# A change to a kernel

A Trainium2 kernel in raw Bass. Each change is traced through the code before it is run; then its result is given, and at the end why.

## The inputs

From the reference program:

~~~python
kernel_name = 'mk_decoder_preln_d2_seqx_r8_8fcdd1'
~~~

The reference program's inputs, by name, type and shape:

~~~text
x: float32 [2, 256, 512]
ctx_4096: float32 [2, 512, 512]
L0_xattn_x1_scale: float32 [1]
L0_xattn_x1_zp: float32 [1]
L0_xattn_x2_scale: float32 [1]
L0_xattn_x2_zp: float32 [1]
L0_ffn_w_gate: float32 [1376, 512]
L0_ffn_w_up: float32 [1376, 512]
L0_ffn_w_down: float32 [512, 1376]
L1_attn_freqs_cos: float32 [1, 64]
L1_attn_freqs_sin: float32 [1, 64]
L1_attn_wq: float32 [4096, 512]
L1_attn_wk: float32 [1024, 512]
L1_attn_wv: float32 [1024, 512]
L1_attn_wo: float32 [512, 4096]
L1_attn_k_cache: float32 [128, 32, 8, 128]
L1_attn_v_cache: float32 [128, 32, 8, 128]
L1_attn_block_idx: int32 [16]
L1_xattn_Wq: float32 [1536, 512]
L1_xattn_Wk: float32 [384, 512]
L1_xattn_Wv: float32 [384, 512]
L1_xattn_Wo: float32 [512, 1536]
L1_ffn_gate_w: float32 [512, 8]
L1_ffn_expert_w: float32 [8, 512, 512]
~~~

## The kernel

This version passes the check below. Parts that the changes do not touch are left out, as marked.

~~~python
from contextlib import ExitStack
import numpy as np
import concourse.bass as bass
from concourse import mybir
F32, BF16, U32, I32 = mybir.dt.float32, mybir.dt.bfloat16, mybir.dt.uint32, mybir.dt.int32
U16 = mybir.dt.uint16
F8, FR = mybir.dt.float8e4, mybir.dt.float32r
ALU, ACT, AX = mybir.AluOpType, mybir.ActivationFunctionType, mybir.AxisListType
P = 128
B, S, D = 2, 256, 512
TOK = B * S
RT = TOK // P
KT = D // P
CTX = 512
TOPK = int(np.log(D))
LAGS = TOPK - 1
HALF = D // 2 + 1
MX = 32
INTER = 1376
IT = -(-INTER // P)
IP = IT * P
ROUND = 1.5 * 2.0 ** 23
EXPONENT = 0x7F800000
EXPONENT16 = 0x7F80
TINY = 2.0 ** -100
# ... lines 26 to 30 left out
KK = KEYS // P
# ... lines 32 to 49 left out
FIRST_TILES = (("k", 0), ("q", 0), ("q", 1), ("k", 1), ("q", 2), ("q", 3), ("k", 2), ("k", 3))
# ... lines 51 to 53 left out
def decoder_kernel(nc, x, ctx, ctx_t, qscale, wgu, wd, dft, idft, nyq, freqs, wq1, wk1, wv1, wo1,
                   kcache, vcache, block_idx, wq2, wk2, wv2, wo2, gate_w, expert_w, out):
    es = ExitStack()
    with es:
# ... lines 58 to 61 left out
        X = sb("X", [P, RT, D])
        h_base = nc.sbuf_base
        H = sb("H", [P, RT, D])
# ... lines 65 to 68 left out
        identf = sb("identf", [P, P])
# ... lines 70 to 73 left out
        stats = sb("stats", [P, RT, 6])
        mean_var = sb("mean_var", [P, RT, 2])
        neg_mean = sb("neg_mean", [P, RT])
        parts2 = sb("parts2", [P, RT, D // 64])
        var_eps = sb("var_eps", [P, RT])
        rstd = sb("rstd", [P, RT])
# ... lines 80 to 83 left out
        dzs = sb("dzs", [P, 2])
        dconst = sb("dconst", [P, 1])
        rowsum = sb("rowsum", [P, RT])
# ... lines 87 to 97 left out
        blkinv = sb("blkinv", [P, IP // MX])
        blkscale = sb("blkscale", [P, IP // MX])
# ... lines 100 to 129 left out
        KNH = parts_at("KNH", base2 + 16384, 2048).rearrange("p (g t) -> p g t", g=KV1)
# ... lines 131 to 138 left out
        G = [at(offset, LAGS * D).rearrange("p (i f) -> p i f", i=LAGS) for offset in (23808, 38144, 0, 11520)]
        DG = [at(34048, 1024), at(21760, 512)]
        KC = at(0, 4096).rearrange("p (b g t) -> p b g t", b=NSEL, g=KV1)
        KN = at(16384, 2048).rearrange("p (g t) -> p g t", g=KV1)
# ... lines 143 to 157 left out
        idle = EV0[:, 0, CTX // P:KK, :].rearrange("p k c -> p (k c)")
# ... lines 159 to 179 left out
        HQ = at(65536, 2048, BF16).rearrange("p (r f) -> p r f", r=RT)
        IQT = at(69632, IP, BF16).rearrange("p (k t) -> p k t", k=IT)
        H8 = at(72448, D, F8)
        HQ_COPY = at(42240, 2048, BF16).rearrange("p (r f) -> p r f", r=RT)
        WGU = at(106688, KT * 2 * IP, BF16).rearrange("p (k c) -> p k c", k=KT)
        WD = at(106688 + KT * 2 * IP * 2, IT * D, BF16).rearrange("p (k o) -> p k o", k=IT)
        WQ = at(86016, 2048).rearrange("p (j k c) -> p j k c", j=GH, k=KT)
        WO = at(94208, 2048).rearrange("p (j o) -> p j o", j=GH)
        QTH = parts_at("QTH", base + 102400, 2048).rearrange("p (j t) -> p j t", j=GH)
# ... lines 189 to 207 left out
        QT = at(133120, 2048).rearrange("p (j t) -> p j t", j=GH)
        KCL = parts_at("KCL", base, 4096).rearrange("p (b g t) -> p b g t", b=NSEL, g=KV1)
        KNL = parts_at("KNL", base + 16384, 2048).rearrange("p (g t) -> p g t", g=KV1)
# ... lines 211 to 213 left out
        QTL = parts_at("QTL", base + 133120, 2048).rearrange("p (j t) -> p j t", j=GH)
        HTL = parts_at("HTL", h_base, 2048).rearrange("p (k t) -> p k t", k=KT)
        OTL = parts_at("OTL", ht_base, 2048).rearrange("p (j t) -> p j t", j=GH)
        PS = es.enter_context(nc.psum_tensor("PS", [P, 8, 512], F32))
        def bank(n):
            return PS[:, n, :]
# ... lines 220 to 228 left out
        names = """x_in qs_in dft_in freqs_in gw_in bidx_in ctxn_in ctxt_in ew_in wx_in0 wx_in1 wx_in2 wx_in3 kc_in vc_in
            wq_rounded cn_scaled cn_clipped
            vn_out0 vn_out1 vr_in v_hi v_ready pt_hi w2_in w2_hi w2_ready
            ek_in spilled kch_ready kcl_ready w_hi w_ready ht_hi ht_lo q_raw q_hi ot_hi exw_hi exw_ready
            wkv_in wk_in wo_in exw_in0 exw_in1 h2_out out_done
# ... lines 234 to 240 stand in the diff
            ot_half ot_half_hi ot_half_ev q_moved ot_moved q_psum q_cos q_ready vn_psum vn_ev
            sc_ready nmax_ready exp_done rsum_ready pn_ready pt_psum pt_out1 pt_out0 ot_psum ot_ev
            y_psum y_added
            lg_psum lg_diff lg_exp me_psum me_added""".split()
        s = {n: sem(n) for n in names}
# ... lines 246 to 252 left out
        NCH = IT
        CHUNKS = [2 * D] * NCH + [IP] * (D // P)
        CONTEXT_AT = {0: (0,), 2: (1, 2), 3: (3,), 4: (4,), 5: (5,), 6: (6,), 7: (7,), 13: (8, 9)}
        CONTEXT_LATE = ((10, 11, 12), (13, 14, 15))
# ... lines 257 to 260 left out
        def chunk_blocks(c):
            return (2, D // MX) if c < NCH else (1, IP // MX)
        def interleaved(ap, c):
            t, _ = chunk_blocks(c)
            return ap.rearrange("p (t e b) -> p t e b", t=t, e=MX)
        def tops(c):
            n, (t, _) = CHUNKS[c], chunk_blocks(c)
            half, quarter = (top_scratch[int(c >= NCH)][:, a:b] for a, b in ((0, n // 2), (n // 2, 3 * n // 4)))
            return [ap.rearrange("p (t e b) -> p t e b", t=t, e=MX >> i + 1) for i, ap in enumerate((half, quarter))]
# ... lines 270 to 272 left out
        def repeated(ap, c):
            t, b = chunk_blocks(c)
            return of_blocks(ap, c).unsqueeze(2).broadcast_to([P, t, MX, b])
# ... lines 276 to 295 left out
        def blocks(ap, n):
            return ap.rearrange("p (b e) -> p b e", e=MX)
        def spread(ap, nb):
            return ap[:, 0:nb].unsqueeze(2).broadcast_to([P, nb, MX])
        block = es.enter_context(nc.Block())
        @block.sync
        def _(sp):
            def load_chunk(c):
                if c >= 4:
                    sp.wait_ge(s["wq_rounded"], c - 3)
                dst = weight_chunk(c)
                if c < NCH:
                    src = wgu[c * 2 * P:(c + 1) * 2 * P, :].rearrange("(t p) f -> p t f", p=P)
                    dst = dst.rearrange("p (t f) -> p t f", t=2)
                else:
                    src = wd[(c - NCH) * P:(c - NCH + 1) * P, :]
                sp.dma_start(dst, src).then_inc(s[f"wx_in{c % 4}"], 16)
            load_chunk(0)
            sp.dma_start(X[:], x.rearrange("(r p) f -> p r f", p=P)).then_inc(s["x_in"], 16)
# ... lines 315 to 326 left out
            sp.wait_ge(s["h_ready"], RT)
# ... lines 328 to 330 left out
            for n in range(1, 4):
                load_chunk(n + 1)
                sp.wait_ge(s["cn_used"], n)
# ... lines 334 to 428 left out
            sp.wait_ge(s["b_psum"], RT)
# ... lines 430 to 444 left out
            sp.wait_ge(s["down_used"], RT)
# ... lines 446 to 465 left out
            for r in range(RT):
                sp.wait_ge(s["me_added"], RT * (NEXP - 1) + r + 1)
                sp.dma_start(out[r * P:(r + 1) * P, :], X[:, r, :]).then_inc(s["out_done"], 16)
            sp.wait_ge(s["out_done"], 16 * RT)
        @block.gpsimd
        def _(pool):
            pool.memset(identf[:], 0.0).then_inc(s["pool_chain"], 1)
# ... lines 473 to 485 left out
            def layer_norm(stage, halves=range(2)):
                if stage < 3:
                    pool.wait_ge(s["ln_var"], stage + 1)
                    pool.tensor_tensor(rstd[:], var_eps[:], minus_half[:], ALU.pow).then_inc(s["ln_rstd"], 1)
                    return
                for half in halves:
                    rows = slice(2 * half, 2 * half + 2)
                    pool.wait_ge(s["ln_var"], norm_steps(stage) + half + 1)
                    pool.tensor_tensor(rstd[:, rows], var_eps[:, rows], minus_half[:, rows], ALU.pow)\
                        .then_inc(s["ln_rstd"], 1)
            layer_norm(0)
            def context_quantised(n):
# ... lines 498 to 501 left out
                pool.tensor_scalar(CQ[:, n // 2, (n % 2) * 2:(n % 2) * 2 + 2, :], CN, qconst[:, 0:1], qconst[:, 1:2],
                                   ALU.mult, ALU.add).then_inc(s["cn_used"], 1)
# ... lines 504 to 508 left out
            pool.wait_ge(s["qs_ready"], 1)
# ... lines 510 to 527 left out
            def attention(first, groups, hd):
                def group(g, gg, first_group=False, last=False):
                    for u in range(UNITS):
                        pool.wait_ge(s["rsum_ready"], UNITS * gg + u + 1)
                        pool.tensor_tensor(PR[:, u % 4, :], PR[:, u % 4, :],
                                           rsum[:, u % 4:u % 4 + 1].broadcast_to([P, KEYS]),
                                           ALU.mult).then_inc(s["pn_ready"], 1)
# ... lines 535 to 567 left out
        def _(act):
            def transposed(i):
                c0 = S if i == 1 else 0
                for k in (0, 2):
                    act.wait_ge(s["ht_psum"], KT * i + k + 1)
                    act.activation(HT[:, k, c0:TOK], bank(k)[:, c0:TOK], ACT.Copy).then_inc(s["ht_act"], 1)
                if i:
                    for k in range(KT):
# ... lines 576 to 578 left out
                        act.activation(fr(HTH[:, k, :]), HT[:, k, :], ACT.Copy).then_inc(s["ht_hi"], 1)
            def squared(stage):
                act.wait_ge(s["ln_mean"], stage + 1)
# ... lines 582 to 584 left out
            def weight_hi(raw, hi, heads=1):
                act.activation(fr(hi), raw, ACT.Copy).then_inc(s["w_hi"], heads)
            def context_step(n):
                act.wait_ge(s["ectx_psum"], n + 1)
                b, m = divmod(n, 8)
                if m < 4:
                    o, i = EK0[:, m, b, 0:CTX], bank(6 + n % 2)[0:HD2, :]
                else:
                    o, i = EV0[:, b, m - 4, :], bank(6 + n % 2)[:, 0:KV2 * HD2]
                act.activation(o, i, ACT.Copy).then_inc(s["ectx_ev"], 1)
            def weight_step(w):
# ... lines 596 to 600 left out
                else:
                    d, part = divmod(w - NCH, 2)
                    k0, k1 = (0, 8) if part == 0 else (8, IT)
                    act.activation(WD[:, k0:k1, d * P:(d + 1) * P],
                                   bankb(4 + w % 2)[:, 0:(k1 - k0) * P].rearrange("p (k c) -> p k c", c=P),
                                   ACT.Copy).then_inc(s["wt_ev"], 1)
            def tap_diagonals(r):
                if r == 0:
                    act.wait_ge(s["tapw_ready"], 1)
                    act.wait_ge(s["ident"], 1)
                    act.wait_ge(s["cn_used"], 4)
# ... lines 612 to 616 left out
            def caps(c):
# ... lines 618 to 620 left out
                for cap, sign in zip(block_caps[c % 2], (1.0, -1.0)):
                    act.activation(of_blocks(cap, c), of_blocks(block_top[c % 2], c), ACT.Copy, scale=1.5 * sign)\
# ... lines 623 to 625 left out
            def context_clipped(n):
                act.wait_ge(s["cn_scaled"], n + 1)
                act.activation(CN, CN, ACT.Identity, bias=qconst[:, 2:3]).then_inc(s["act_chain"], 1)
                act.wait_ge(s["act_chain"], 2 * n + 1)
                act.activation(CN, CN, ACT.Relu, bias=qconst[:, 3:4], scale=-1.0).then_inc(s["act_chain"], 1)
                act.wait_ge(s["act_chain"], 2 * n + 2)
                act.activation(CN, CN, ACT.Relu, bias=qconst[:, 4:5], scale=-1.0).then_inc(s["cn_clipped"], 1)
# ... lines 633 to 641 left out
            for c in range(len(CHUNKS)):
# ... lines 643 to 646 left out
                for n in CONTEXT_AT.get(c, ()):
                    context_step(n)
# ... lines 649 to 657 left out
            act.wait_ge(s["dzs_ready"], 1)
            for b in range(B):
                act.wait_ge(s["csum_psum"], b + 1)
                act.activation(CSD[:, b, :], bank(4 + b), ACT.Copy, scale=dzs[:, 0:1]).then_inc(s["csum_used"], 1)
            for n in CONTEXT_LATE[0]:
                context_step(n)
            def quantised_out(r, bk, psum, ready):
                act.wait_ge(s[psum], r + 1)
# ... lines 666 to 677 stand in the diff
                if r >= 2:
                    act.wait_ge(s["sg_free"], r - 1)
                act.activation(SG[r % 2], PS[:, 0:3, :].rearrange("p a n -> p (a n)")[:, 0:IP], ACT.Silu)\
                   .then_inc(s["tanh_ready"], 1)
            def inner_transposed(r, part):
                k0, k1 = ((0, 8), (8, IT))[part]
                act.wait_ge(s["iqt_psum"], 2 * r + part + 1)
                act.activation(IQT[:, k0:k1, :],
                               bankb(6)[:, 0:(k1 - k0) * P].rearrange("p (k c) -> p k c", c=P),
                               ACT.Copy).then_inc(s["iqt_ready"], 1)
# ... lines 688 to 690 left out
            for r in range(1, RT):
                if r == RT - 1:
                    gate_tanh(1)
                quantised_out(r, 6 + r % 2, "hqt_psum", "hqt_ready")
            def new_values_out1(n):
                act.wait_ge(s["vn_psum"], n + 1)
                if n >= 2:
# ... lines 698 to 708 stand in the diff
                if r + 2 < RT:
                    gate_tanh(r + 2)
                elif r == RT - 1:
                    new_values_out1(2)
                inner_transposed(r, 1)
                if r == 0:
                    act.wait_ge(s["spilled"], 32)
                    act.wait_ge(s["kc_in"], 16 * NSEL)
                for b in ((0,), (4,), (8, 12), ())[r]:
# ... lines 718 to 723 stand in the diff
            def rope_cos(n, table):
                act.wait_ge(s["q_psum"], n + 1)
                act.wait_ge(s["q_raw"], n)
                act.activation(QTMP, bank(B_MISC), ACT.Copy, scale=table[:, 0:1]).then_inc(s["q_cos"], 1)
            def first_cos(p):
# ... lines 729 to 731 left out
                act.activation(QTMP, bank(FIRST_BANKS[p]), ACT.Copy,
                               scale=(rope_k if FIRST_TILES[p][0] == "k" else rope_q)[:, 0:1]).then_inc(s["q_cos"], 1)
            def attention(first, groups, rotated, hd, new_values_out, prepare):
                tiles = PK if first else GH
                q_out, q_hi, v_out = (Q_OUT2, Q_HI2, V_OUT2) if first else (Q_OUT, Q_HI, V_OUT)
                def queries_out(G, j):
# ... lines 738 to 740 left out
                    else:
# ... lines 742 to 744 left out
                        act.activation(QT[:, j, :], bank(B_MISC), ACT.Copy,
                                       scale=float(hd) ** -0.5).then_inc(s["q_raw"], heads_done(first, j))
                def queries_hi(G, j):
                    act.wait_ge(s["q_raw"], KPAIRS + GH * G + j + 1)
                    act.activation(fr(QTH[:, j, :]), QT[:, j, :], ACT.Copy).then_inc(s["q_hi"], heads_done(first, j))
                def head_out(G, j):
                    act.wait_ge(s["ot_psum"], GH * G + j + 1)
                    act.activation(fr(OTH[0:hd, j, :]), bank(B_OT)[0:hd, :], ACT.Copy).then_inc(s["ot_hi"], 1)
                def exps(U, slot, pair):
                    act.wait_ge(s["nmax_ready"], U + 1)
                    act.activation(PR[:, slot, :], SC[pair][:, 0:KEYS], ACT.Exp, bias=nmax[:, slot:slot + 1],
                                   accum_out=psum_exp[:, slot:slot + 1]).then_inc(s["exp_done"], 1)
                def group(g, tail, last):
                    for u in range(UNITS):
# ... lines 759 to 766 left out
                        for half in range(2):
                            act.wait_ge(s["pt_psum"], 2 * U + half + 1)
                            act.activation(fr(PTH[:, (u // 4) % 2, 3 * half:3 * half + 3, u % 4 * P:(u % 4 + 1) * P]),
                                           bank(B_PT[half])[:, 0:3 * P].rearrange("p (k c) -> p k c", k=3),
                                           ACT.Copy).then_inc(s["pt_hi"], 1)
# ... lines 772 to 785 left out
                        if not first and u == (2 if tail else 4):
                            act.wait_ge(s["vr_in"], 16 * (g + 1))
                            act.activation(fr(VSH), VS1, ACT.Copy).then_inc(s["v_hi"], 1)
                        if first and u == (3 if tail else 4):
                            for i, (a, b) in enumerate(V2_PIECES):
                                act.wait_ge(s["vr_in"], 16 * KV1 + 48 * (g - KV1) + 16 * 3)
                                act.activation(fr(VH2[:, a:b, :]), VR2[i], ACT.Copy).then_inc(s["v_hi"], 1)
# ... lines 793 to 821 left out
            def second_weights_hi():
# ... lines 823 to 826 left out
                act.activation(fr(WK2H), WK2, ACT.Copy).then_inc(s["w2_hi"], 1)
# ... lines 828 to 830 left out
            for h in range(KV2):
                act.activation(fr(EKH[:, h, :, 0:CTX]), EK[:, h, :, 0:CTX], ACT.Copy).then_inc(s["kch_ready"], 1)
            act.activation(fr(WV2H), WV2, ACT.Copy).then_inc(s["w2_hi"], 1)
            transposed(2)
            for n in range(KV2):
                act.wait_ge(s["vn_psum"], 4 + n + 1)
                act.activation(EK[:, n, :, CTX:KEYS], bank(n)[0:HD2, :].rearrange("p (b t) -> p b t", b=B),
                               ACT.Copy).then_inc(s["vn_ev"], 1)
# ... lines 839 to 846 left out
            def first_experts_hi():
                for e in range(2):
                    act.wait_ge(s[f"exw_in{e}"], 16)
                    act.activation(fr(EXWH[:, e]), EXW[:, e], ACT.Copy).then_inc(s["exw_hi"], 1)
# ... lines 851 to 854 left out
            def expert_hi(i, e):
                act.wait_ge(s[f"exw_in{e}"], 16 * (i + 1))
                act.activation(fr(EXWH[:, e]), EXW[:, e], ACT.Copy).then_inc(s["exw_hi"], 1)
# ... lines 858 to 861 left out
        def _(dve):
            chain = [0]
            def step(ins):
                chain[0] += 1
                ins.then_inc(s["dve_chain"], 1)
                dve.wait_ge(s["dve_chain"], chain[0])
            def layer_norm(stage, first=None, second=None):
                if stage < 3:
                    def summed(out):
                        step(dve.tensor_reduce(parts2[:], parts.rearrange("p r (b e) -> p r b e", e=8),
                                               AX.X, ALU.add))
                        step(dve.tensor_reduce(out, parts2[:], AX.X, ALU.add))
                    for r in range(RT):
                        ins = dve.tensor_reduce(parts[:, r, :], X[:, r, :].rearrange("p (b e) -> p b e", e=8),
                                                AX.X, ALU.add)
                    step(ins)
                    summed(mean_var[:, :, 0])
                    dve.tensor_scalar(neg_mean[:], mean_var[:, :, 0], -1.0 / D, None, ALU.mult)\
                       .then_inc(s["ln_mean"], 1)
                    step(dve.tensor_scalar(mean_var[:, :, 0], mean_var[:, :, 0], 1.0 / D, None, ALU.mult))
                    if first:
                        first()
                    for r in range(RT):
                        dve.wait_ge(s["ln_squared"], RT * stage + r + 1)
                        ins = dve.tensor_reduce(parts[:, r, :], H[:, r, :].rearrange("p (b e) -> p b e", e=8),
                                                AX.X, ALU.add)
                    step(ins)
                    summed(var_eps[:])
                    dve.tensor_scalar(var_eps[:], var_eps[:], 1.0 / D, 1e-5, ALU.mult, ALU.add)\
                       .then_inc(s["ln_var"], 1)
# ... lines 892 to 898 stand in the diff
                        dve.wait_ge(s["ln_rstd"], norm_steps(stage) + r // 2 + 1)
                    dve.tensor_scalar(H[:, r, :], X[:, r, :], mean_var[:, r, 0:1], rstd[:, r:r + 1],
                                      ALU.subtract, ALU.mult).then_inc(s["h_ready"], 1)
            def row_stats(stage, r):
                dve.bn_stats(stats[:, r, :], X[:, r, :]).then_inc(s["ln_stats"], 1)
                if r % 2:
                    dve.wait_ge(s["ln_stats"], RT * (stage - 3) + r + 1)
                    for i in (r - 1, r):
                        ins = dve.bn_aggr(mean_var[:, i, :], stats[:, i, :])
                    step(ins)
                    dve.tensor_scalar(var_eps[:, r - 1:r + 1], mean_var[:, r - 1:r + 1, 1], 1e-5, None, ALU.add)\
                       .then_inc(s["ln_var"], 1)
            def transposed(i):
                c0 = S if i == 1 else 0
# ... lines 913 to 920 left out
            def block_scale(src, nb, down):
                step(dve.tensor_reduce(blkamax[:, 0:nb], src, AX.X, ALU.max, apply_absolute_value=True))
                a = blkamax[:, 0:nb].bitcast(U32)
                step(dve.tensor_scalar(a, a, EXPONENT, None, ALU.bitwise_and))
                step(dve.tensor_scalar(blkscale[:, 0:nb], blkamax[:, 0:nb], TINY, down, ALU.max, ALU.mult))
                step(dve.reciprocal(blkinv[:, 0:nb], blkscale[:, 0:nb]))
            def weight_exponents(c):
                dve.wait_ge(s[f"wx_in{c % 4}"], 16 * (c // 4 + 1))
                halves = weight_chunk(c).bitcast(U16).rearrange("p (n h) -> p n h", h=2)
                dve.tensor_scalar(weight_magic(c).bitcast(U16), halves[:, :, 1], EXPONENT16, None, ALU.bitwise_and)\
                   .then_inc(s["wexp_ready"], 1)
            def weight_shifted(c):
                w = weight_chunk(c)
                dve.wait_ge(s["magic_ready"], c + 1)
                dve.scalar_tensor_tensor(w, weight_magic(c), ROUND / 2, w, ALU.mult, ALU.subtract)\
                   .then_inc(s["wx_shifted"], 1)
            def weight_top(c):
# ... lines 938 to 940 left out
                dve.tensor_reduce(of_blocks(block_top[c % 2], c), tops(c)[1].rearrange("p t e b -> p t b e"),
                                  AX.X, ALU.max).then_inc(s["amax_ready"], 1)
            def weight_halves(c, i):
                src = tops(c)[0] if i else interleaved(weight_magic(c), c)
                n = MX >> i + 1
# ... lines 946 to 949 left out
                dve.tensor_tensor(tops(c)[i], src[:, :, 0:n, :], src[:, :, n:2 * n, :], ALU.max)\
                   .then_inc(s["tops_ready"], 1)
            def weight_rounded(c):
# ... lines 953 to 955 left out
                dve.scalar_tensor_tensor(WQ8[:, c % 2, 0:CHUNKS[c]], weight_magic(c), ROUND / 2, weight_chunk(c),
                                         ALU.mult, ALU.subtract).then_inc(s["wq_rounded"], 1)
            def weight_least(c):
                dve.wait_ge(s["amax_ready"], c + 1)
                dve.tensor_scalar(of_blocks(block_step[c % 2], c), of_blocks(block_top[c % 2], c), 0.25, None, ALU.mult)\
# ... lines 961 to 974 left out
            def weight_step(c, begun=False):
# ... lines 976 to 987 left out
                if ahead:
                    weight_top(c + 1)
                weight_capped(c, 1)
                if ahead:
                    weight_least(c + 1)
# ... lines 993 to 1006 stand in the diff
                else:
                    q8 = q8.rearrange("p (e b) -> p e b", e=MX)
# ... lines 1009 to 1015 stand in the diff
            weight_top(0)
            weight_least(0)
            weight_grid(0)
            dve.wait_ge(s["x_in"], 16)
            layer_norm(0, lambda: weight_shifted(0), lambda: weight_rounded(0))
            dve.wait_ge(s["qs_in"], 16)
            dve.reciprocal(inv_s[:], qs[:].rearrange("p (i c) -> p c i", c=2)[:, 0, :]).then_inc(s["qs_ready"], 1)
            transposed(0)
            def quantised_constants():
                step(dve.tensor_tensor(s12[:], qs[:, 0:1], qs[:, 2:3], ALU.mult))
                step(dve.tensor_scalar(dz[:], qs[:].rearrange("p (i c) -> p c i", c=2)[:, 1, :], -1.0, 128.0,
                                       ALU.mult, ALU.add))
                step(dve.tensor_scalar(dzs[:], dz[:], s12[:, 0:1], None, ALU.mult))
                dve.tensor_scalar(dconst[:], dzs[:, 0:1], dz[:, 1:2], float(D), ALU.mult, ALU.mult)\
                   .then_inc(s["dzs_ready"], 1)
                dve.wait_ge(s["dzs_ready"], 1)
            def rope_constants():
# ... lines 1033 to 1035 left out
                step(dve.tensor_scalar(rope_k[64:128, 1:2], cs[64:128, 1:2], -1.0, None, ALU.mult))
                step(dve.tensor_scalar(rope_q[:], rope_k[:], float(HD1) ** -0.5, None, ALU.mult))
# ... lines 1038 to 1043 left out
            for i in range(2):
                dve.tensor_tensor(SQ[:, i, :], SQ[:, i, :], SQ[:, i + 2, :], ALU.add).then_inc(s["power_ready"], 1)
# ... lines 1046 to 1057 left out
            step(dve.tensor_scalar(rowbase[:], rowbase[:], 2.0 * D, None, ALU.mult))
            dve.tensor_tensor(tapoff[:], top_at[:, :, 0:LAGS],
                              rowbase[:].unsqueeze(2).broadcast_to([P, RT, LAGS]), ALU.add)\
               .then_inc(s["off_ready"], 1)
            step(dve.tensor_reduce(tapm[:], tapv[:], AX.X, ALU.max))
            dve.tensor_tensor(tapv[:], tapv[:], tapm[:].unsqueeze(2).broadcast_to([P, RT, TOPK]), ALU.subtract)\
# ... lines 1064 to 1066 left out
            step(dve.tensor_reduce(tapm[:], tapw[:], AX.X, ALU.add))
            step(dve.reciprocal(tapm[:], tapm[:]))
            dve.tensor_tensor(tapw[:], tapw[:], tapm[:].unsqueeze(2).broadcast_to([P, RT, TOPK]), ALU.mult)\
# ... lines 1070 to 1072 left out
            for r in range(RT):
                dve.wait_ge(s["tap_psum"], r + 1)
                dve.tensor_tensor(X[:, r, :], X[:, r, :], bank(r), ALU.add).then_inc(s["tap_added"], 1)
            dve.wait_ge(s["tap_added"], RT)
            layer_norm(1, quantised_constants, rope_constants)
            dve.wait_ge(s["h_ready"], 2 * RT)
            for r in range(RT):
                h = H[:, r, :]
                step(dve.tensor_scalar(h, h, inv_s[:, 0:1], qs[:, 1:2], ALU.mult, ALU.add))
# ... lines 1082 to 1091 stand in the diff
                dve.scalar_tensor_tensor(X[:, r, :], H[:, r, :], rowsum[:, r:r + 1], X[:, r, :],
# ... lines 1093 to 1105 stand in the diff
                dve.wait_ge(s["tanh_ready"], r + 1)
                dve.wait_ge(s["up_psum"], r + 1)
                sg = SG[r % 2]
                dve.tensor_tensor(sg, sg, PS[:, 3:6, :].rearrange("p a n -> p (a n)")[:, 0:IP], ALU.mult)\
                   .then_inc(s["up_used"], 1)
                dve.wait_ge(s["up_used"], r + 1)
                if r == RT - 1:
                    normalised(3, (0, 1))
# ... lines 1114 to 1125 stand in the diff
                dve.scalar_tensor_tensor(dst[0:64, :], bank(bk)[64:128, :], table[64:128, 1:2], QTMP[0:64, :],
                                         ALU.mult, ALU.add)
                dve.scalar_tensor_tensor(dst[64:128, :], bank(bk)[0:64, :], table[0:64, 1:2], QTMP[64:128, :],
                                         ALU.mult, ALU.add).then_inc(s["q_raw"], 1)
            def split_rows(n, lo, raw, hi, heads=1):
                dve.wait_ge(s["q_raw"], n + 1)
# ... lines 1132 to 1134 left out
            def attention(first, groups, rotated, hd, first_rows, last_queries, prepare):
                tiles = PK if first else GH
                q_out, q_split, v_out = (Q_OUT2, Q_SPLIT2, V_OUT2) if first else (Q_OUT, Q_SPLIT, V_OUT)
                def row_max(U, slot, pair):
                    dve.wait_ge(s["sc_ready"], U + 1)
                    dve.tensor_reduce(nmax[:, slot:slot + 1], SC[pair][:, 0:KEYS], AX.X, ALU.max, negate=True)\
                       .then_inc(s["nmax_ready"], 1)
                def row_sum(U, slot):
                    dve.wait_ge(s["exp_done"], U + 1)
                    dve.reciprocal(rsum[:, slot:slot + 1], psum_exp[:, slot:slot + 1]).then_inc(s["rsum_ready"], 1)
# ... lines 1145 to 1156 left out
                def output_added(G, r, bk):
                    dve.wait_ge(s["y_psum"], RT * G + r + 1)
                    dve.tensor_tensor(X[:, r, :], X[:, r, :], bank(bk), ALU.add).then_inc(s["y_added"], 1)
# ... lines 1160 to 1220 left out
            def first_rows(p):
                kind, n = FIRST_TILES[p]
                if kind == "k":
                    dst, hi, lo = (k[:, 2 * n:2 * n + 2, :].rearrange("p g t -> p (g t)") for k in (KN, KNH, KNL))
                else:
                    dst, hi, lo = (q[:, n, :] for q in (QT, QTH, QTL))
# ... lines 1227 to 1261 left out
            for r in range(RT):
                ins = dve.max(top8[:, r, :], logit[:, r, :])
            step(ins)
            for r in range(RT):
                ins = dve.max_index(top_at[:, r, :], top8[:, r, :], logit[:, r, :])
# ... lines 1267 to 1273 left out
            for r in range(RT):
                dve.tensor_scalar(wexp[:, r, :], iota8[:], gate_at[:, r, 0:1], gate_p[:, 0, r:r + 1],
                                  ALU.is_equal, ALU.mult)
                ins = dve.tensor_scalar(wexp2[:, r, :], iota8[:], gate_at[:, r, 1:2], gate_p[:, 1, r:r + 1],
# ... lines 1278 to 1280 left out
            def two_experts(i, last):
                for e in range(2):
                    for r in range(RT):
                        dve.wait_ge(s["me_psum"], RT * (2 * i + e) + r + 1)
                        dve.scalar_tensor_tensor(X[:, r, :], bank(4 * e + r), wexp[:, r, bass.ds(2 * i + e, 1)],
                                                 X[:, r, :], ALU.mult, ALU.add).then_inc(s["me_added"], 1)
# ... lines 1287 to 1294 left out
        def _(pe):
            def transposed(i, rows=range(RT)):
                for r in rows:
                    pe.wait_ge(s["h_ready"], RT * (i and i + 2) + r + 1)
# ... lines 1299 to 1307 left out
            def context_step(n):
                b, m = divmod(n, 8)
                pe.wait_ge(s["ctxt_in"], 16 * (b + 1))
                if n >= 2:
                    pe.wait_ge(s["ectx_ev"], n - 1)
                for k in range(KT):
                    if m < 4:
                        mm = pe.matmul(bank(6 + n % 2)[0:HD2, :], EWK[:, k, m * HD2:(m + 1) * HD2], CTXT[:, k, :],
                                       start=k == 0, stop=k == KT - 1)
                    else:
                        mm = pe.matmul(bank(6 + n % 2)[:, 0:KV2 * HD2], CTXT[:, k, (m - 4) * P:(m - 3) * P],
                                       EWV[:, k, :], start=k == 0, stop=k == KT - 1)
                mm.then_inc(s["ectx_psum"], 1)
# ... lines 1321 to 1344 left out
            for n in CONTEXT_AT[0]:
                context_step(n)
            weight_step(1)
            pe.wait_ge(s["power_ready"], 2)
            for r in range(RT):
                o, rows = bank(r)[:, 0:HALF], slice(r * P, (r + 1) * P)
# ... lines 1351 to 1353 left out
            def taps(r):
                pe.wait_ge(s["dg_ready"], TOPK * (r + 1))
                pe.wait_ge(tap_in[r], 16 * LAGS)
                for k in range(TOPK):
                    src = H[:, r, :] if k == LAGS else G[r][:, k, :]
                    mm = pe.matmul(bank(r), tap_diagonal(r, k), src, start=k == 0, stop=k == LAGS)
                mm.then_inc(s["tap_psum"], 1)
            for c in range(2, len(CHUNKS)):
# ... lines 1362 to 1364 left out
                for n in CONTEXT_AT.get(c, ()):
                    context_step(n)
            pe.wait_ge(s["cn_used"], 4)
            pe.wait_ge(s["wt_ev"], steps[0])
            for b in range(B):
                for k in range(KT):
                    mm = pe.matmul(bank(4 + b), onesb[:], CQ[:, b, k, :], start=k == 0, stop=k == KT - 1)
                mm.then_inc(s["csum_psum"], 1)
            def quantised_transposed(r, bk):
                for k in range(KT):
                    mm = pe.transpose(bankb(bk)[:, k * P:(k + 1) * P], HQ[:, r, k * P:(k + 1) * P], identb[:])
                return mm
            for n in CONTEXT_LATE[0]:
# ... lines 1378 to 1386 stand in the diff
                                   start=k == 0, stop=k == KT - 1)
                mm.then_inc(s["b_psum"], 1)
            pe.wait_ge(s["b_used"], RT)
            for n in CONTEXT_LATE[1]:
                context_step(n)
            pe.wait_ge(s["ectx_ev"], 16)
            def ffn_input(r):
                pe.wait_ge(s["hq_ready"], r + 1)
# ... lines 1395 to 1414 left out
            def inner_transposed(r, part):
                if part == 0:
                    pe.wait_ge(s["iq_ready"], r + 1)
                if r or part:
                    pe.wait_ge(s["iqt_ready"], 2 * r + part)
                k0, k1 = ((0, 8), (8, IT))[part]
                for n in range(k0, k1):
# ... lines 1422 to 1432 stand in the diff
            for r in range(1, RT):
                if r == RT - 1:
                    gate(1)
                ffn_input(r)
            up(1)
            pe.wait_ge(s["hqt_ready"], RT)
# ... lines 1439 to 1647 left out
            def first_product(p):
# ... lines 1649 to 1651 left out
                elif p == 3:
                    pe.wait_ge(s["down_used"], RT)
# ... lines 1654 to 1725 left out
def tables():
# ... lines 1727 to 1733 left out
    inv = np.cos(2 * np.pi * np.outer(f, lag) / D) * np.where(f == 0, 1, 2)[:, None] / D
    nyq = (np.cos(np.pi * lag) - 1)[None, :] / D
    fwd = fwd.reshape(KT, P, KT, P).transpose(1, 0, 2, 3)
    inv = inv.reshape(2, P, HALF).transpose(1, 0, 2)
    return fwd.astype(np.float32), inv.astype(np.float32), nyq.astype(np.float32)
def kernel(**inputs):
# ... lines 1740 to 1763 left out
    fwd, inv, nyq = tables()
# ... lines 1765 to 1800 left out
~~~

## The check

Each version is built for the chip and then run in the instruction-level simulator with its race detector on. The run must end, and the outputs must be finite and agree with the reference within bounds. A version can fail by a data race, a semaphore race, a deadlock, NaN or inf, wrong values, a read of memory that it has not written, or a refusal by the build. The simulator fills memory that was never written with NaN and refuses most reads of bytes that still belong to an earlier tile. The race detector takes semaphore waits and drains, with what follows from them, as order. Queue order serves between TensorE's matmuls and transposes, except in the row-tile case below; on another engine it does not order a compute instruction's write after an earlier compute instruction's read, whatever the distance. It also counts as data races, when nothing orders them, two engines on one PSUM bank and 32-partition quadrant, reads included; two matmuls from different row tiles of one tiling mode into one bank and quadrant; and two Pool instructions in which different Q7 cores both read or both write the same 16 partitions, the cores being counted from each operand's start partition. A wait on an engine's compute instruction covers its earlier compute instructions. Most reads of SBUF or PSUM bytes last written under another tensor's name are refused, padding included.

## Change 1, to the kernel above

~~~diff
--- before.py
+++ after.py
@@ -234,7 +234,7 @@
             consts ident rowbase_done iota_done pool_chain act_chain dve_chain
             ln_stats ln_mean ln_squared ln_var ln_rstd h_ready ht_psum ht_act ht_dve
             dft_psum sq_ready power_ready corr_psum tap_diff tap_exp off_ready tapw_ready dg_ready tap_psum tap_added
-            qs_ready dzs_ready row_summed cn_used csum_psum csum_used q1_ready at_psum at_ready b_psum b_used
+            qs_ready dzs_ready row_summed row_const h_act cn_used csum_psum csum_used q1_ready at_psum at_ready b_psum b_used
             wexp_ready wx_shifted tops_ready amax_ready step_ready magic_ready caps_ready wq_capped wq8_ready wt_psum wt_ev ectx_psum ectx_ev
             ht0_psum ht0_ready hq_ready hqt_psum hqt_ready gate_psum up_psum tanh_ready up_used sg_free iq_ready iqt_psum iqt_ready
             down_psum down_used
@@ -666,12 +666,18 @@
                 act.activation(HQT[:, :, r * P:(r + 1) * P], bankb(bk)[:, 0:D].rearrange("p (k c) -> p k c", k=KT),
                                ACT.Copy).then_inc(s[ready], 1)
             for r in range(RT):
-                act.wait_ge(s["q1_ready"], r + 1)
+                quantised_out(r, r, "at_psum", "at_ready")
                 act.activation(HQ_COPY[:, r, :], HQ[:, r, :], ACT.Copy, accum_out=rowsum[:, r:r + 1]).then_inc(s["row_summed"], 1)
-                quantised_out(r, r, "at_psum", "at_ready")
             squared(2)
-            for n in CONTEXT_LATE[1]:
+            for n in CONTEXT_LATE[1][:-1]:
                 context_step(n)
+            act.wait_ge(s["ln_rstd"], 3)
+            for r in (2, 3):
+                act.activation(H[:, r, :], X[:, r, :], ACT.Identity, bias=neg_mean[:, r:r + 1]).then_inc(s["h_act"], 1)
+            for r in (2, 3):
+                act.wait_ge(s["h_act"], r - 1)
+                act.activation(H[:, r, :], H[:, r, :], ACT.Copy, scale=rstd[:, r:r + 1]).then_inc(s["h_act"], 1)
+            context_step(CONTEXT_LATE[1][-1])
             quantised_out(0, 6, "hqt_psum", "hqt_ready")
             def gate_tanh(r):
                 act.wait_ge(s["gate_psum"], r + 1)
@@ -698,11 +704,15 @@
                     act.wait_ge(s[f"vn_out{n % 2}"], 16)
                 act.activation(VNEW[:, n % 2, :], bank(4 + n % 2), ACT.Copy)\
                    .then_inc(s["vn_ev"], 1)
+            def down_out(r):
+                act.wait_ge(s["down_psum"], r + 1)
+                act.activation(X[:, r, :], bank(7), ACT.Copy).then_inc(s["down_used"], 1)
             for r in range(RT):
                 if r == RT - 1:
                     for k in range(KT):
                         act.wait_ge(s["ht0_psum"], k + 1)
                         act.activation(HT[:, k, 0:S], bank(k)[:, 0:S], ACT.Copy).then_inc(s["ht0_ready"], 1)
+                    down_out(RT - 2)
                     new_values_out1(0)
                     new_values_out1(1)
                 inner_transposed(r, 0)
@@ -718,6 +728,8 @@
                     act.activation(fr(KCH[:, b:b + 4]), KC[:, b:b + 4], ACT.Copy).then_inc(s["kch_ready"], 1)
                 act.wait_ge(wq_in[r], 16)
                 weight_hi(WQ[:, r], WQH[:, r])
+                if r != RT - 2:
+                    down_out(r)
             new_values_out1(3)
             act.wait_ge(s["consts"], 2)
             act.activation(gate_e[:], minus_half[:], ACT.Exp).then_inc(s["act_chain"], 1)
@@ -892,7 +904,7 @@
                     if second:
                         second()
                     dve.wait_ge(s["ln_rstd"], stage + 1)
-                normalised(stage, range(RT))
+                normalised(stage, range(2 if stage == 2 else RT))
             def normalised(stage, rows):
                 for r in rows:
                     if stage >= 3 and r % 2 == 0:
@@ -993,14 +1005,16 @@
                     weight_grid(c + 1)
             def act_quant(dst, src, n, q8, natural, transposed_parts=0):
                 nb = n // MX
+                block_scale(blocks(src, n) if natural else src.rearrange("p (e b) -> p b e", e=MX), nb, 16.0)
+                return quantised_row(dst, src, n, q8, natural, blkscale[:, 0:nb], blkinv[:, 0:nb], transposed_parts)
+            def quantised_row(dst, src, n, q8, natural, scale, inv, transposed_parts=0):
+                nb = n // MX
                 if natural:
-                    block_scale(blocks(src, n), nb, 16.0)
-                    step(dve.tensor_tensor(blocks(src, n), blocks(src, n), spread(blkinv, nb), ALU.mult))
+                    step(dve.tensor_tensor(blocks(src, n), blocks(src, n),
+                                           inv.unsqueeze(2).broadcast_to([P, nb, MX]), ALU.mult))
                 else:
-                    block_scale(src.rearrange("p (e b) -> p b e", e=MX), nb, 16.0)
                     src_eb = src.rearrange("p (e b) -> p e b", e=MX)
-                    step(dve.tensor_tensor(src_eb, src_eb, blkinv[:, 0:nb].unsqueeze(1).broadcast_to([P, MX, nb]),
-                                           ALU.mult))
+                    step(dve.tensor_tensor(src_eb, src_eb, inv.unsqueeze(1).broadcast_to([P, MX, nb]), ALU.mult))
                 step(dve.tensor_scalar(q8, src, 7.5 / 64, -7.5 / 64, ALU.min, ALU.max, saturate=False))
                 if natural:
                     q8 = blocks(q8, n).rearrange("p b e -> p e b")
@@ -1009,7 +1023,7 @@
                     if transposed_parts:
                         dve.wait_ge(s["iqt_psum"], transposed_parts)
                 return dve.tensor_tensor(dst.rearrange("p (e b) -> p e b", e=MX), q8,
-                                         blkscale[:, 0:nb].unsqueeze(1).broadcast_to([P, MX, nb]), ALU.mult)
+                                         scale.unsqueeze(1).broadcast_to([P, MX, nb]), ALU.mult)
             weight_exponents(0)
             weight_halves(0, 0)
             weight_halves(0, 1)
@@ -1082,10 +1096,12 @@
                 step(dve.tensor_scalar(h, h, 0.0, 255.0, ALU.max, ALU.min))
                 dve.tensor_scalar(HQ[:, r, :], h, ROUND, -(ROUND + 128.0), ALU.add, ALU.add)\
                    .then_inc(s["q1_ready"], 1)
-            dve.wait_ge(s["row_summed"], RT)
             dve.wait_ge(s["csum_used"], B)
-            step(dve.tensor_scalar(rowsum[:], rowsum[:], dzs[:, 1:2], dconst[:, 0:1], ALU.mult, ALU.add))
             for r in range(RT):
+                dve.wait_ge(s["row_summed"], r + 1)
+                dve.tensor_scalar(rowsum[:, r:r + 1], rowsum[:, r:r + 1], dzs[:, 1:2], dconst[:, 0:1],
+                                  ALU.mult, ALU.add).then_inc(s["row_const"], 1)
+                dve.wait_ge(s["row_const"], r + 1)
                 dve.wait_ge(s["b_psum"], r + 1)
                 step(dve.scalar_tensor_tensor(H[:, r, :], bank(4 + r), s12[:, 0:1], CSD[:, r // 2, :],
                                               ALU.mult, ALU.add))
@@ -1093,13 +1109,27 @@
                                          ALU.add, ALU.add).then_inc(s["b_used"], 1)
             dve.wait_ge(s["b_used"], RT)
             layer_norm(2)
-            dve.wait_ge(s["h_ready"], 3 * RT)
-            for r in range(RT):
-                act_quant(HQ[:, r, :], H[:, r, :], D, H8, True).then_inc(s["hq_ready"], 1)
+            dve.wait_ge(s["h_ready"], 2 * RT + 2)
+            act_quant(HQ[:, 0, :], H[:, 0, :], D, H8, True).then_inc(s["hq_ready"], 1)
+            dve.wait_ge(s["hq_ready"], 1)
+            nb = D // MX
+            amax3, scale3, inv3 = (idle[:, 3 * nb * i:3 * nb * (i + 1)] for i in range(3))
+            for r in range(1, RT):
+                if r >= 2:
+                    dve.wait_ge(s["h_act"], r + 1)
+                ins = dve.tensor_reduce(amax3[:, nb * (r - 1):nb * r], blocks(H[:, r, :], D), AX.X, ALU.max,
+                                        apply_absolute_value=True)
+            dve.sem_inc(s["h_ready"], 2)
+            step(ins)
+            step(dve.tensor_scalar(amax3.bitcast(U32), amax3.bitcast(U32), EXPONENT, None, ALU.bitwise_and))
+            step(dve.tensor_scalar(scale3, amax3, TINY, 16.0, ALU.max, ALU.mult))
+            step(dve.reciprocal(inv3, scale3))
+            for r in range(1, RT):
+                of_row = slice(nb * (r - 1), nb * r)
+                quantised_row(HQ[:, r, :], H[:, r, :], D, H8, True, scale3[:, of_row], inv3[:, of_row])\
+                    .then_inc(s["hq_ready"], 1)
                 dve.wait_ge(s["hq_ready"], r + 1)
-            def down_added(r):
-                dve.wait_ge(s["down_psum"], r + 1)
-                dve.tensor_tensor(X[:, r, :], X[:, r, :], bank(7), ALU.add).then_inc(s["down_used"], 1)
+            def down_stats(r):
                 dve.wait_ge(s["down_used"], r + 1)
                 row_stats(3, r)
             for r in range(RT):
@@ -1114,12 +1144,12 @@
                 act_quant(IQ, sg, IP, I8, False, 2 * r).then_inc(s["iq_ready"], 1)
                 dve.sem_inc(s["sg_free"], 1)
                 if r:
-                    down_added(r - 1)
+                    down_stats(r - 1)
             for b in range(0, NSEL, 4):
                 dve.wait_ge(s["kch_ready"], b // 4 + 1)
                 dve.tensor_tensor(fr(KCL[:, b:b + 4]), KC[:, b:b + 4], KCH[:, b:b + 4], ALU.subtract)\
                     .then_inc(s["kcl_ready"], 1)
-            down_added(RT - 1)
+            down_stats(RT - 1)
             dve.wait_ge(s["down_used"], RT)
             def rotate(n, bk, dst, table):
                 dve.wait_ge(s["q_cos"], n + 1)
@@ -1378,9 +1408,13 @@
                 context_step(n)
             pe.wait_ge(s["csum_used"], B)
             pe.wait_ge(s["ectx_ev"], 16 - len(CONTEXT_LATE[1]))
-            for r in range(RT):
+            def cross_rows(r):
                 pe.wait_ge(s["q1_ready"], r + 1)
                 quantised_transposed(r, r).then_inc(s["at_psum"], 1)
+            cross_rows(0)
+            for r in range(RT):
+                if r + 1 < RT:
+                    cross_rows(r + 1)
                 pe.wait_ge(s["at_ready"], r + 1)
                 for k in range(KT):
                     mm = pe.matmul(bank(4 + r), HQT[:, k, r * P:(r + 1) * P], CQ[:, r // 2, k, :],
@@ -1422,11 +1456,12 @@
                     mm = pe.transpose(bankb(6)[:, (n - k0) * P:(n - k0 + 1) * P], IQ[:, n * P:(n + 1) * P], identb[:])
                 mm.then_inc(s["iqt_psum"], 1)
             def down(r):
-                pe.wait_ge(s["iqt_ready"], 2 * r + 2)
                 if r:
                     pe.wait_ge(s["down_used"], r)
+                pe.matmul(bank(7), identf[:], X[:, r, :], start=True, stop=False)
+                pe.wait_ge(s["iqt_ready"], 2 * r + 2)
                 for k in range(IT):
-                    mm = pe.matmul(bank(7), IQT[:, k, :], WD[:, k, :], start=k == 0, stop=k == IT - 1)
+                    mm = pe.matmul(bank(7), IQT[:, k, :], WD[:, k, :], start=False, stop=k == IT - 1)
                 mm.then_inc(s["down_psum"], 1)
             gate(0)
             up(0)
~~~

### Trace

1. Hunks in order.
- Names: adds `row_const`, `h_act`.
- ACT cross loop: drops the `q1_ready` wait; `quantised_out` precedes the `HQ_COPY` copy. ACT normalises H rows 2, 3 (`neg_mean`, `rstd`, `h_act`) between context steps 14 and 15.
- ACT `down_out(r)`: bank 7 into `X[:, r]`, increments `down_used`; row 2 is issued early in trip 3.
- ACT calls `down_out(r)` at the end of trips 0, 1, 3.
- DVE `layer_norm(2)` normalises rows 0, 1 only.
- `act_quant` is split into `quantised_row` (two hunks).
- DVE `rowsum` is scaled per row, with `row_const`.
- DVE takes scales of rows 1 to 3 into `idle`; `sem_inc(h_ready, 2)`; `down_added` becomes `down_stats`.
- Calls renamed.
- PE `cross_rows` runs one row ahead (banks r, 4+r).
- PE `down`: fp32 identity matmul of X into bank 7, then accumulation.

2. ACT's read of `HQ[:, r]` without `q1_ready`. PE waits `q1_ready >= r+1` before `at_psum` r+1, and ACT waits `at_psum >= r+1` in `quantised_out`. The chain orders it. DVE's later rewrite of `HQ[:, r]` follows its waits on `row_summed` and `b_psum`.

3. `rowsum` per row. ACT writes column r, `row_summed` r+1; DVE waits for that, scales it, and waits `row_const >= r+1` before the reader. Columns are disjoint. One incrementer per semaphore.

4. `cross_rows`. PE order: transposes 0, 1, matmul 0, transpose 2, matmul 1, transpose 3, matmuls 2, 3. ACT reads bank r while PE writes bank r+1 or 4+r; these differ. No cycle arises: `q1_ready` reaches 4 before DVE waits on `b_psum`.

5. ACT normalisation of rows 2, 3. `ln_rstd` counts one per stage below 3, so 3 is stage 2. It follows `ln_var` 3, which follows DVE's `neg_mean` write, the X writes (`b_used` 4) and the `step(ins)` over the reduces that read the squares in H. The first two activations give `h_act` 1, 2; the waits are `r - 1` = 1, 2; the scaled writes give 3, 4. DVE waits `r + 1` = 3, 4. The counts fit. `mean_var` is not touched by ACT. The next write of `neg_mean` or `rstd[:, 2:4]` comes at stage 3, after DVE passed `h_act` 4.

6. Operand legality there. `ACT.Identity` with a pointer bias has the form of `context_clipped`; `ACT.Copy` with pointer scale has the form of `CSD`. The Trainium skill's ScalarE: Activation LUTs page allows per-partition scale and bias. (x − mean) rounded, times rstd, equals DVE's subtract then multiply, with `neg_mean` = sum × (−1/512) exact to sign.

7. Deadlock? Context steps 13, 14 need PE, which waits `b_used` 4 only. `ln_rstd` 3 needs `squared(2)`, issued earlier. PE's `ectx_ev >= 16` needs step 15, behind `ln_rstd` 3, which needs nothing from PE's later work. No cycle.

8. `h_ready` count. Stages 0, 1 give 8; rows 0, 1 give 9, 10; DVE waits for 10. `dve.sem_inc(s["h_ready"], 2)` lifts 10 to 12. Stage 3 gives 13 to 16; PE's `transposed(1)` waits `4*3 + r + 1` = 13 to 16. Is there a wait for 11 or 12? The old `3 * RT` wait is removed; the printed waits are 4, 8, 10, 1 to 4, 13 to 16, 17 to 20. The sequencer increment is issued after DVE's own wait for 10, so it cannot fill that wait, and it precedes the stage 3 increments in DVE's stream. A wait for 13 is met only after the +2 and the first stage 3 write. Totals agree with the old 12.

9. `idle` as scratch. `nb` = 16; `amax3`, `scale3`, `inv3` are columns 0:48, 48:96, 96:144 of `EV0[:, 0, 4:KK, :]`. KEYS = 768 from the six probability tiles gives KK = 6, so `idle` has two key tiles; context steps write `EV0[:, b, 0..3]` only. Each slice is written through `idle` before it is read, with `step` between. What else is carved from `idle` lies in lines 159 to 179, left out. The partition count of `EV0` is 128, by `bank(...)[:, 0:KV2*HD2]`. Which later writers touch those bytes depends on lines left out; DVE's last read is covered by `hq_ready` 4.

10. Neighbours on DVE. The three reduces write disjoint columns; `step(ins)` on the last covers all. Row 1 of H is covered by `h_ready` 10. In `quantised_row`, the in-place multiply of `H[:, r]` follows the reduce through `step`. `H8` is rewritten only after `hq_ready >= r+1` (and 1 for row 0). `blkscale` read of row 0 is finished by the same wait. Values match the old per-row scales.

11. `down(r)`: is X read in order? The matmul reads `X[:, r]`, last written before `b_used` 4, on which PE waited. `start=True` clears bank 7's bits, writes all 512 columns on 128 partitions and sets them; the bf16 matmuls add, as the Trainium skill's PSUM — Partial Sum Buffer page describes. No other write enters bank 7 inside the group: `inner_transposed` uses bank 6.

12. Bank 7 at `down(0)`: the `iqt_ready` wait now comes after the first write. Earlier users: context step 15 (PE waited `ectx_ev` 16) and `ffn_input` rows 1, 3 (bank `6 + r % 2` = 7), read by ACT under `hqt_ready`. PE has `pe.wait_ge(s["hqt_ready"], RT)` at line 1438, before the left-out loop that calls `down`. That closes it, provided `down(0)` lies after 1438, as the printed order implies. For r > 0, `down_used >= r` covers ACT's read.

13. ACT's write of `X[:, r]` against earlier reads. DVE's stage 2 reads precede `iq_ready`, hence `iqt_psum`, `iqt_ready`, `down_psum`. ACT's own reads of rows 2, 3 are covered by `h_act` waits 1, 2. PE's read is covered by `down_psum`. `down_stats` waits `down_used >= r+1`.

14. Order of `down_used` and cycles. ACT issues rows 0, 1 at trip ends, row 2 in trip 3 after the `ht0` copies, row 3 last: counts 1 to 4 in order. Trip 3: `ht0_psum` needs `h_ready` 13, 14 from `normalised(3, (0, 1))`, needing `down_stats(1)`, needing `down_out(1)`, issued in trip 1. `down_out(2)` needs PE's `down(2)`, whose place relative to the `vn_psum` products is left out; bank 4+n readers follow it on ACT. Formerly `down_added(2)` came after `iq_ready` 4, so PE's `down(2)` could sit after work needing `inner_transposed(3, 0)`; the old DVE order does not exclude that, and the PE loop is left out. `down_out(0)` at trip 0's end blocks `inner_transposed(1, 0)` on ACT; a PE order placing both transposes of row 1 before `down(0)` would block, but `IQT` has one buffer that `down(r)` must read before row r+1 overwrites it, so `down(r)` precedes `inner_transposed(r+1, 0)` on PE. The same holds for row 2.

15. Weighing. No printed line gives a fault. The riskiest new access is the early identity matmul into bank 7, closed by `pe.wait_ge(s["hqt_ready"], RT)` and `down_used`. Remaining risk lies in the aliasing of `idle`, the unseen PE order and the bare `sem_inc`. The forecast is a pass.

Verdict before the run: it passes the check (chance of passing: 66 in 100).

### Result

The version passed the check. It also gave the right result on a Trainium2 chip.

## Why change 1 passed

A near version failed with a data race:

~~~text
PsumBankConflict: PSUM bank conflict (core 0): Activation READ(PS) and the earlier DVE READ(PS) both use PSUM bank 7, partitions 0-31, and nothing orders them: the earlier instruction is DVE instruction #321 and engine Activation is only synchronized with DVE instructions through #313.
Prior Instruction I-3527 : DVE BNStats wait:S[down_psum]>=1 out=[dt.float32@stats_set:[[24, 128], [1, 6]]] in=[dt.float32@PS_set+3584:[[4096, 128], [1, 512]]]  update:S[ln_stats]++1
Current Instruction I-1530 : ACT Activation wait:S[down_psum]>=1 out=[dt.float32@X_set:[[2048, 128], [1, 512]]] in=[dt.float32@PS_set+3584:[[4096, 128], [1, 512]], 0, 1, 0] func=ActivationFunctionType.Copy  update:S[down_used]++1
~~~

From that version to this one:

~~~diff
--- before.py
+++ after.py
@@ -912,6 +912,6 @@
                     dve.tensor_scalar(H[:, r, :], X[:, r, :], mean_var[:, r, 0:1], rstd[:, r:r + 1],
                                       ALU.subtract, ALU.mult).then_inc(s["h_ready"], 1)
-            def row_stats(stage, r, src=None):
-                dve.bn_stats(stats[:, r, :], X[:, r, :] if src is None else src).then_inc(s["ln_stats"], 1)
+            def row_stats(stage, r):
+                dve.bn_stats(stats[:, r, :], X[:, r, :]).then_inc(s["ln_stats"], 1)
                 if r % 2:
                     dve.wait_ge(s["ln_stats"], RT * (stage - 3) + r + 1)
@@ -1131,6 +1131,6 @@
                 dve.wait_ge(s["hq_ready"], r + 1)
             def down_stats(r):
-                dve.wait_ge(s["down_psum"], r + 1)
-                row_stats(3, r, bank(7))
+                dve.wait_ge(s["down_used"], r + 1)
+                row_stats(3, r)
             for r in range(RT):
                 dve.wait_ge(s["tanh_ready"], r + 1)
@@ -1141,5 +1141,4 @@
                 dve.wait_ge(s["up_used"], r + 1)
                 if r == RT - 1:
-                    dve.wait_ge(s["down_used"], 2)
                     normalised(3, (0, 1))
                 act_quant(IQ, sg, IP, I8, False, 2 * r).then_inc(s["iq_ready"], 1)
@@ -1460,5 +1459,4 @@
                 if r:
                     pe.wait_ge(s["down_used"], r)
-                    pe.wait_ge(s["ln_stats"], r)
                 pe.matmul(bank(7), identf[:], X[:, r, :], start=True, stop=False)
                 pe.wait_ge(s["iqt_ready"], 2 * r + 2)
~~~

The weak place is bank 7 after `down(r)`. The deciding rule is on the Trainium skill's PSUM — Partial Sum Buffer page: two engines on one bank and quadrant at once collide, read against read included. The message applies the same rule.

In the near version `down_stats` did `dve.wait_ge(s["down_psum"], r + 1)` and `row_stats(3, r, bank(7))`, while `down_out` read bank 7 behind the same wait. The message names that pair: I-3527 (DVE BNStats) and I-1530 (ACT Copy), both with `wait:S[down_psum]>=1`, both reading `PS_set+3584`, which is 7 × 512. Each was ordered after TensorE, neither after the other. On a chip the page predicts an error status and wrong reads when they overlap (not run).

This version waits `dve.wait_ge(s["down_used"], r + 1)`, and `bn_stats` reads `X[:, r, :]` in SBUF. ACT is the one printed reader of the down result in bank 7, and its copy carries the `down_used` increment. That count orders DVE's read of X after ACT's write, and through `pe.wait_ge(s["down_used"], r)` it orders the next identity matmul after ACT's read. Before the change DVE was the single reader; the change moves that role to ACT without adding a second reader.

The trace in hindsight. Steps 12 and 13 decided it: step 13 cites the `down_used >= r+1` wait, though as an order on X, not as keeping DVE off bank 7; step 15 ranked another access as riskiest.

Step 4 is false in "PE writes bank r+1 or 4+r": bank 4+r waits `at_ready >= r+1`, so the concurrent banks are r+1 and 3+r, still disjoint from r. Step 7 is false in "waits `b_used` 4 only": steps 13 and 14 also wait `ctxt_in` 32 and `ectx_ev` 12, 13.

Steps 9, 12 and 14 rested on left-out lines; KEYS = 768 was inferred. The run settles the `idle` aliasing, PE's order and the bare `sem_inc`: no race, no deadlock, right values on the chip.

To carry over. When a change moves the evacuation of a PSUM bank to another engine, list every engine that reads that bank: two readers behind the same matmul semaphore are not ordered with each other. Check that the second consumer reads the SBUF copy behind the evacuating instruction's increment, or otherwise waits on it.
